# A change to a kernel

A Trainium2 kernel in raw Bass. Each change is traced through the code before it is run; then its result is given, and at the end why.

## The inputs

From the reference program:

~~~python
kernel_name = 'mk_seq_postln_d1_jaxref_r4_a4c088'
~~~

The reference program's inputs, by name, type and shape:

~~~text
L0_attn_hidden_states: float32 [2, 2048, 256]
L0_attn_w_qkv: float32 [1024, 256]
L0_attn_w_gated: float32 [512, 256]
L0_attn_w_proj: float32 [256, 512]
L0_attn_decay: float32 [8]
L0_ffn_w_gate: float32 [704, 256]
L0_ffn_w_up: float32 [704, 256]
L0_ffn_w_down: float32 [256, 704]
~~~

## The kernel

This version passes the check below. Parts that the changes do not touch are left out, as marked.

~~~python
from contextlib import ExitStack
import numpy as np
import concourse.bass as bass
from concourse import mybir
from concourse.alu_op_type import AluOpType as ALU
F32 = mybir.dt.float32
BF16 = mybir.dt.bfloat16
F32R = mybir.dt.float32r
U32 = mybir.dt.uint32
I32 = mybir.dt.int32
ACT = mybir.ActivationFunctionType
AX = mybir.AxisListType
P = 128
BATCH, SEQ, DM = 2, 2048, 256
QK, VD, HEADS = 256, 512, 8
DQ, DV = QK // HEADS, VD // HEADS
FF = 704
BLOCK = 16
KC = DM // P
CHUNKS = SEQ // P
TILES = BATCH * CHUNKS
PAIRS = QK // 2
GROUPS = 2
PER = HEADS // GROUPS
WIN = 2 * QK + 2 * VD
BANK = 512
GU = 2 * FF
GU_TILES = GU // P
VC = VD // P
FC = -(-FF // P)
F_AT = [min(P * c, FF - P) for c in range(FC)]
F_OLD = FC * P - FF
EPS = 1e-5
FP4_MAX, SCALE_MIN = 6.0, 1e-12
TIE_DOWN = 1.0 + 2.0 ** -22
EXPONENT = 0x7F800000
ROUNDER_BY, ROUNDER_FROM = 0.75 * 2.0 ** 22, 1.125 * 2.0 ** 22
FP4_STEPS = 5
RSQRT_GUESS = 0x5F3759DF
POW_STEPS = 2 + P.bit_length() - 1
POW_PITCH = 264
LOOP_FROM, LOOP_TO = 3, TILES // 2 - 1
PIECES = 2 * (LOOP_TO - LOOP_FROM)
W4 = GU_TILES * DM + KC * FF
PIECE = W4 // PIECES
assert PIECE * PIECES == W4 and PIECE % BLOCK == 0
NORMS = HEADS + 1
ZEROED = 6
LAST_PAIR = 4
NORM_STEPS = 14
def slot(h):
    return 2 * (h % PER) + h // PER
def retention_ffn(nc, x_tok, x_feat, w_in, w_proj, w_gu, w_down, decay, tables, eye, pow_dram, out):
    with ExitStack() as ctx:
        def sb(name, shape, dt=F32):
            return ctx.enter_context(nc.sbuf_tensor(name, shape, dt))
        def psum(name, shape):
            return ctx.enter_context(nc.psum_tensor(name, shape, F32))
        def sem(name):
            return ctx.enter_context(nc.semaphore(name))
        proj = psum("proj", [P, 3, BANK])
        turn = psum("turn", [P, BANK])
        score = psum("score", [P, 2, BANK])
        mixed = psum("mixed", [P, BANK])
        upd_y = psum("upd_y", [P, GROUPS * DV + DM])
        upd = upd_y[:, 0:GROUPS * DV].rearrange("p (g v) -> p g v", v=DV)
        y = upd_y[:, GROUPS * DV:]
        ident = sb("ident", [P, P])
        win_hi = sb("win_hi", [P, KC, WIN], F32R)
        win_lo = sb("win_lo", [P, KC, WIN], F32R)
        w4 = sb("w4", [P, W4])
        wgu_hi = sb("wgu_hi", [P, KC, GU], F32R)
        wgu_lo = sb("wgu_lo", [P, KC, GU], F32R)
        powers = sb("powers", [HEADS, POW_PITCH])
        dcol = sb("dcol", [HEADS, 1])
        dq = sb("dq", [P, GROUPS, P])
        inv_count = sb("inv_count", [P, NORMS])
        shared = sb("shared", [P, 7 * HEADS * P])
        def views(buffer, *shapes):
            parts, at = [], 0
            for shape in shapes:
                size = int(np.prod(shape))
                axes = "abc"[:len(shape)]
                dims = dict(zip(axes, shape))
                flat = buffer[:, at:at + size]
                parts.append(flat if len(shape) == 1 else flat.rearrange(f"p ({' '.join(axes)}) -> p {' '.join(axes)}", **dims))
                at += size
            return parts
        rot, vs, gate, gated, state_bd, ret, dmask = views(
            shared, (2, 2 * QK), (2, VD), (2, VD), (2, VD), (2, GROUPS, PER * DV), (HEADS, P), (HEADS, P))
        xf = sb("xf", [P, 2, KC, P])
        x_hi = sb("x_hi", [P, 2, KC, P], F32R)
        x_lo = sb("x_lo", [P, 2, KC, P], F32R)
        xt = sb("xt", [P, 2, DM])
        tab = sb("tab", [P, 2, 2, PAIRS])
        qk = sb("qk", [P, 2, 2, PAIRS])
        qk_cos = sb("qk_cos", [P, 2, 2, PAIRS])
        qk_sin = sb("qk_sin", [P, 2, 2, PAIRS])
        qkT = sb("qkT", [P, 2 * GROUPS, P])
        qdT = sb("qdT", [P, GROUPS, P])
# ... lines 101 to 118 left out
        resid = sb("resid", [P, 2, DM])
        x1 = sb("x1", [P, TILES, DM])
        def quantiser(name, cols, bufs, unit=None, rounder=None):
            unit = sb(name + "_unit", [P, bufs, cols]) if unit is None else unit
            rounder = sb(name + "_rounder", [P, bufs, cols]) if rounder is None else rounder
            return {"amax": sb(name + "_amax", [P, cols // BLOCK]), "inv": sb(name + "_inv", [P, cols // BLOCK]),
                    "scale": sb(name + "_scale", [P, bufs, cols // BLOCK]),
# ... lines 126 to 129 left out
        w_fp4 = quantiser("w", PIECE, 1)
        x_fp4 = quantiser("x", DM, 2)
        x_steps = sb("x_steps", [P, TILES, DM], BF16)
        x_scales = sb("x_scales", [P, TILES, DM // BLOCK])
        to_state = 2 * (2 * QK + 3 * VD)
        silu, h, hq, resid2, y_out, _, h_unit, h_rounder, xqT = views(
# ... lines 136 to 182 left out
        w4_down = w4[:, GU_TILES * DM:W4].rearrange("p (r k) -> p r k", k=FF)
        raw, wproj = views(x1[:].rearrange("p t k -> p (t k)"), (KC, WIN), (VC, DM))
        GU_COLS = [(BANK * j, min(BANK, GU - BANK * j)) for j in range(3)]
        G1 = FF - BANK
        U1 = BANK - G1
        GU_GROUPS = [(c, r, min(4, GU_TILES - r)) for c in range(KC) for r in range(0, GU_TILES, 4)]
        W_GROUPS = len(GU_GROUPS) + FC // 2
        W_FIRST = 3
# ... lines 191 to 193 left out
        def need(eng, s, value):
            if not (isinstance(value, int) and value <= 0):
                eng.wait_ge(s, value)
        def both_loops(eng, body, ffn_body, finish, turn_weights=None):
            first, last = 2 * LOOP_FROM, 2 * LOOP_TO
            for n in range(-2, first):
                body(n, n % 2, None)
            with eng.Fori(LOOP_FROM, LOOP_TO) as i:
                for b in range(2):
                    body(2 * i + b, b, 2 * i + b - first)
            for n in range(last, TILES):
                body(n, n % 2, None)
                if turn_weights is not None:
                    for group in range(W_FIRST) if n < TILES - 1 else range(W_FIRST, W_GROUPS):
                        turn_weights(group)
            ffn_body(-2, 0)
            ffn_body(-1, 1)
            for n in range(first):
                finish(n)
                ffn_body(n, n % 2)
            finish(first)
            with eng.Fori(LOOP_FROM, LOOP_TO) as i:
                for b in range(2):
                    ffn_body(2 * i + b, b)
            for n in range(last, TILES + 5):
                ffn_body(n, n % 2)
        def valid(n):
            return not isinstance(n, int) or 0 <= n < TILES
        def in_turn(n):
            return valid(n) and valid(n + 2)
        def carried(n):
            return valid(n) and valid(n + BATCH)
        def loads(n, b):
            return 16 * ((n - b) // 2 + 1) if isinstance(n, int) else 8 * (n - b) + 16
        block = ctx.enter_context(nc.Block())
        @block.sync
        def _(sp):
            def load_xf(c, b):
                n = 2 * c + b
                need(sp, x_hi_ready, n - 1)
                need(sp, x_lo_ready, n - 1)
                sp.dma_start(xf[:, b], xf_dram[c, b]).then_inc(ld_xf[b], 16)
            def load_xt(c, b):
                need(sp, resid_done, 2 * c + b - 1)
                sp.dma_start(xt[:, b], xt_dram[c, b]).then_inc(ld_xt[b], 16)
            def load_tab(c):
                need(sp, cos_done, 2 * c)
                need(sp, sin_done, 2 * c)
                sp.dma_start(tab[:], tab_dram[c]).then_inc(ld_tab, 16)
            load_xf(0, 0)
            sp.dma_start(dcol[:], decay.rearrange("(h a) -> h a", a=1)).then_inc(ld_decay, 16)
            load_xf(0, 1)
            load_tab(0)
            sp.dma_start(ident[:], eye).then_inc(ld_const, 16)
            sp.wait_ge(pow_step, POW_STEPS)
            sp.dma_start(pow_dram, powers[:].unsqueeze(1).to_broadcast([HEADS, P, POW_PITCH])).then_inc(pow_saved, 16)
            load_xf(1, 0)
            load_xf(1, 1)
            sp.wait_ge(pow_saved, 16)
            for g in range(GROUPS):
                src = bass.AP(tensor=pow_dram.tensor, offset=g * PER * P * POW_PITCH + P,
                             ap=[[POW_PITCH - 1, P], [P * POW_PITCH, PER], [1, P]])
                sp.dma_start(dmask[:].rearrange("p (j g) t -> p j g t", g=GROUPS)[:, :, g, :], src).then_inc(ld_mask, 16)
            for j in range(PER):
                src = bass.AP(tensor=pow_dram.tensor, offset=j * P * POW_PITCH + P + 1,
                             ap=[[0, DQ], [PER * P * POW_PITCH, GROUPS], [1, P]])
                sp.dma_start(dq[DQ * j:DQ * (j + 1)], src).then_inc(ld_mask, 16)
            for b in range(2):
                load_xt(0, b)
            sp.dma_start(wproj[:], w_proj.rearrange("(c p) n -> p c n", p=P)).then_inc(ld_proj, 16)
            sp.dma_start(w4_gu, w_gu.rearrange("(r p) k -> p r k", p=P)).then_inc(ld_w4, 16)
            sp.dma_start(w4_down, w_down.rearrange("(r p) k -> p r k", p=P)).then_inc(ld_w4, 16)
            load_tab(1)
            with sp.Fori(1, CHUNKS - 1) as c:
                load_xf(c + 1, 0)
                load_xf(c + 1, 1)
                load_xt(c, 0)
                load_tab(c + 1)
                load_xt(c, 1)
            for b in range(2):
                load_xt(CHUNKS - 1, b)
            def store(c, b):
                sp.wait_ge(out_ready, 2 * c + b + 1)
                sp.dma_start(out_dram[c, b], y_out[:, b]).then_inc(stored[b], 16)
            with sp.Fori(0, CHUNKS) as c:
                for b in range(2):
                    store(c, b)
            for b in range(2):
                sp.wait_ge(stored[b], 16 * CHUNKS)
        @block.scalar
        def _(act):
# ... lines 285 to 287 left out
            def split_x(n, b):
                act.wait_ge(ld_xf[b], loads(n, b))
                need(act, g_done, n - 1)
                act.activation(x_hi[:, b], xf[:, b], ACT.Copy).then_inc(x_hi_ready, 1)
            def copy_gatedT(n):
                act.wait_ge(gated_turned, n + 1)
                need(act, y_done, n)
                need(act, gatedT_lo_ready, n)
                act.activation(gatedT_hi[:], turn[:], ACT.Copy)
                act.activation(gatedT[:], turn[:], ACT.Copy).then_inc(gatedT_ready, 1)
            def copy_last_gatedT(n):
                act.wait_ge(gated_turned, n + 1)
                act.wait_ge(y_done, n)
                act.activation(gatedT_hi[:], turn[:], ACT.Copy).then_inc(gatedT_ready, 1)
            def copy_qk(n):
                act.wait_ge(qk_done, n + 1)
                need(act, cos_done, n)
                need(act, sin_done, n)
                act.activation(qk[:].rearrange("p a b j -> p (a b j)"), proj[:, 0], ACT.Copy).then_inc(qk_copied, 1)
            def make_rounder(q, n, b):
                act.wait_ge(q["step"], FP4_STEPS * (n + 1))
                act.activation(q["rounder"][:, b], q["rounder"][:, b], ACT.Copy, bias=ROUNDER_FROM, scale=ROUNDER_BY).then_inc(q["rounder_ready"], 1)
            def copy_qkT(n):
                act.wait_ge(turned, n + 1)
                need(act, scores_done, n)
                need(act, qd_ready, n)
                act.activation(qkT[:].rearrange("p c t -> p (c t)"), turn[:], ACT.Copy).then_inc(qkT_ready, 1)
            def copy_v(n, b):
                act.wait_ge(v_done, n + 1)
                need(act, upd_done, n - 1)
                act.activation(vs[:, b], proj[:, 1], ACT.Copy).then_inc(v_copied, 1)
            def open_gate(n, b):
                act.wait_ge(g_done, n + 1)
                need(act, gated_ready, n - 1)
                act.activation(gate[:, b], proj[:, 2], ACT.Silu).then_inc(gate_ready, 1)
            def normalise_heads(n):
                act.wait_ge(joint_ready, n + 1)
                need(act, gated_ready, n)
                for k in range(HEADS):
                    cols = slice(DV * k, DV * (k + 1))
                    last = act.activation(normed[:, cols], mixed[:, cols], ACT.Identity, bias=shift[:, k:k + 1], scale=rstd[:, k:k + 1])
                last.then_inc(normed_done, 1)
            def scale_state(n, b):
                need(act, state_summed, n)
                if isinstance(n, int) and n == 0:
                    act.wait_ge(zeroed, ZEROED)
                    act.wait_ge(ld_mask, 16 * (GROUPS + PER))
# ... lines 335 to 337 left out
            def norm_x1(n, b):
                act.wait_ge(joint_ready, n + 3)
                act.activation(x1[:, n], resid[:, b], ACT.Identity, bias=shift[:, HEADS:NORMS], scale=rstd[:, HEADS:NORMS]).then_inc(x1_ready, 1)
            def place_state(n, b):
                act.wait_ge(state_summed, n + 1)
                act.wait_ge(out_done, n + 1)
                for j in range(PER):
                    rows = slice(DQ * j, DQ * (j + 1))
                    last = act.activation(state_bd[rows, b, :, DV * j:DV * (j + 1)], state[rows, b], ACT.Copy)
                last.then_inc(state_placed, 1)
            def body(n, b, piece):
                if in_turn(n - 2):
                    copy_gatedT(n - 2)
                if valid(n + 1):
                    copy_qk(n + 1)
                if valid(n + 2) and not (isinstance(n, int) and n < 0):
                    split_x(n + 2, b)
                if valid(n + 1):
                    copy_v(n + 1, 1 - b)
                if valid(n):
                    copy_qkT(n)
                if valid(n - 1):
                    normalise_heads(n - 1)
                if valid(n - 3):
                    norm_x1(n - 3, 1 - b)
                if carried(n):
                    scale_state(n, b)
                if carried(n - 1):
                    place_state(n - 1, 1 - b)
                if valid(n + 1):
                    open_gate(n + 1, 1 - b)
                if valid(n - 4):
                    make_rounder(x_fp4, n - 4, b)
                if piece is not None:
                    make_rounder(w_fp4, piece, 0)
                if isinstance(n, int) and n == 0:
                    act.wait_ge(ld_proj, 16)
                    act.activation(wproj_hi[:], wproj, ACT.Copy).then_inc(wproj_hi_ready, 1)
# ... lines 376 to 381 left out
            def turn_weights(group):
# ... lines 383 to 388 left out
                src = proj[:, group % 3]
                old = DM if c + 2 == FC else BANK
                act.activation(wdown_hi[:, c:c + 2].rearrange("p c n -> p (c n)")[:, 0:old], src[:, 0:old], ACT.Copy).then_inc(w_hi_ready, 1)
                if old < BANK:
                    act.activation(wdown_hi[F_OLD:P, c + 1], src[F_OLD:P, old:BANK], ACT.Copy).then_inc(w_hi_ready, 1)
            def split_xq(n, b):
                act.wait_ge(xT_done, n + 1)
                need(act, gu_done[2], n - 1)
                need(act, xq_lo_ready, n)
                act.activation(xq_hi[:, b].rearrange("p c t -> p (c t)"), turn[:, 0:DM], ACT.Copy)
                act.activation(xqT, turn[:, 0:DM], ACT.Copy).then_inc(xq_hi_ready, 1)
            def open_ffn(n, part):
                act.wait_ge(gu_done[part], n + 1)
                need(act, h_done[1], n)
                cols = (0, BANK) if part == 0 else (BANK, FF)
                act.activation(silu[:, cols[0]:cols[1]], proj[:, part, 0:cols[1] - cols[0]], ACT.Silu).then_inc(silu_done[part], 1)
            def split_h(n, b):
                act.wait_ge(hT_done, n + 1)
                need(act, z_done, n - 1)
                act.activation(hT_hi[:, b, 0:BANK], score[:, 0], ACT.Copy)
                act.activation(hT_hi[:, b, BANK:], score[:, 1, 0:FC * P - BANK], ACT.Copy).then_inc(hT_hi_ready, 1)
            def norm_out(n, b):
                act.wait_ge(pair_ready, n + 4 - b)
                need(act, stored[b], loads(n, b) - 16)
                act.activation(y_out[:, b], resid2[:, b], ACT.Identity, bias=pair["shift"][:, b:b + 1], scale=pair["rstd"][:, b:b + 1]).then_inc(out_ready, 1)
            def norm_last_x1(n, b):
                act.wait_ge(pair_ready, 2)
                act.activation(x1[:, n], resid[:, b], ACT.Identity, bias=pair["shift"][:, b:b + 1], scale=pair["rstd"][:, b:b + 1]).then_inc(x1_ready, 1)
            def ffn_body(n, b):
                if valid(n):
                    open_ffn(n, 0)
                if valid(n + 1):
                    split_xq(n + 1, 1 - b)
                if valid(n - 3):
                    split_h(n - 3, 1 - b)
                if valid(n):
                    open_ffn(n, 1)
                if valid(n - 1):
                    make_rounder(h_fp4, n - 1, 1 - b)
                if valid(n - 5) and b == 0:
                    norm_out(n - 6, 0)
                    norm_out(n - 5, 1)
                if isinstance(n, int) and n == LAST_PAIR:
                    for tile in (TILES - 2, TILES - 1):
                        norm_last_x1(tile, tile % 2)
            def finish(n):
                if n == 0:
                    copy_gatedT(TILES - 2)
                elif n == 1:
                    normalise_heads(TILES - 1)
                    norm_x1(TILES - 3, (TILES - 3) % 2)
                    make_rounder(x_fp4, TILES - 4, 0)
                elif n == 2:
                    copy_last_gatedT(TILES - 1)
                elif n == 3:
                    make_rounder(x_fp4, TILES - 3, 1)
                elif n == 6:
                    for tile in (TILES - 2, TILES - 1):
                        make_rounder(x_fp4, tile, tile % 2)
            both_loops(act, body, ffn_body, finish, turn_weights)
        @block.vector
        def _(dve):
            dve.memset(powers[:], 0.0).then_inc(zeroed, 1)
            dve.memset(state[:], 0.0).then_inc(zeroed, 1)
            dve.memset(state_bd[:], 0.0).then_inc(zeroed, 1)
            dve.memset(stats[:], 1.0).then_inc(zeroed, 1)
            dve.memset(inv_count[:, 0:HEADS], 1.0 / DV).then_inc(zeroed, 1)
            dve.memset(inv_count[:, HEADS:NORMS], 1.0 / DM).then_inc(zeroed, 1)
            dve.wait_ge(zeroed, ZEROED)
            dve.memset(powers[:, P:P + 1], 1.0).then_inc(pow_step, 1)
            dve.wait_ge(ld_decay, 16)
            dve.tensor_copy(powers[:, P + 1:P + 2], dcol[:]).then_inc(pow_step, 1)
            m, steps = 1, 2
            while m < P:
                dve.wait_ge(pow_step, steps)
                dve.tensor_scalar(powers[:, P + 1 + m:P + 1 + 2 * m], powers[:, P + 1:P + 1 + m], powers[:, P + m:P + m + 1],
                                  None, ALU.mult).then_inc(pow_step, 1)
                m, steps = 2 * m, steps + 1
            def rotate_cos(n, b):
                dve.wait_ge(qk_copied, n + 1)
                dve.wait_ge(ld_tab, loads(n, b))
                need(dve, rot_ready, n)
                dve.tensor_tensor(qk_cos[:], qk[:], tab[:, 0].unsqueeze(2).to_broadcast([P, 2, 2, PAIRS]), ALU.mult).then_inc(cos_done, 1)
            def rotate_sum(n, b):
                dve.wait_ge(cos_done, n + 1)
                dve.wait_ge(sin_done, n + 1)
                need(dve, turned, n - 1)
                need(dve, kd_ready, n - 1)
                half = rot[:, b].rearrange("p (w h o e) -> p w h o e", w=2, h=HEADS, o=2)
                part = lambda t, o: t[:, :, o].rearrange("p w (h e) -> p w h e", h=HEADS)
                dve.tensor_tensor(half[:, :, :, 0], part(qk_cos, 0), part(qk_sin, 1), ALU.subtract)
                dve.tensor_tensor(half[:, :, :, 1], part(qk_cos, 1), part(qk_sin, 0), ALU.add).then_inc(rot_ready, 1)
            def decay_scores(n):
                dve.wait_ge(scores_done, n + 1)
                if isinstance(n, int) and n == 0:
                    dve.wait_ge(ld_mask, 16 * (GROUPS + PER))
                need(dve, out_done, n)
                dve.tensor_tensor(ret[:].rearrange("p h t -> p (h t)"), score[:].rearrange("p a t -> p (a t)"),
                                  dmask[:].rearrange("p h t -> p (h t)"), ALU.mult).then_inc(ret_ready, 1)
            def add_resid(n, b):
                dve.wait_ge(y_done, n + 1)
                dve.wait_ge(ld_xt[b], loads(n, b))
                need(dve, x1_ready, n - 1)
                dve.tensor_tensor(resid[:, b], y, xt[:, b], ALU.add).then_inc(resid_done, 1)
            def resid_stats(n, b):
                dve.wait_ge(resid_done, n + 1)
                dve.bn_stats(stats[:, HEADS], resid[:, b]).then_inc(resid_stats_done, 1)
            def head_stats(n):
                dve.wait_ge(out_done, n + 1)
                for k in range(HEADS):
                    last = dve.bn_stats(stats[:, k], mixed[:, DV * k:DV * (k + 1)])
                last.then_inc(head_stats_done, 1)
            def sum_state(n, b):
                dve.wait_ge(upd_done, n + 1)
                dve.wait_ge(state_scaled, n + 1)
                need(dve, state_placed, n - 1)
                dve.tensor_tensor(state[:, b], state_s[:], upd, ALU.add).then_inc(state_summed, 1)
            def mean_sums(st, t, step):
                dve.tensor_tensor(t["msum"][:], st[:, :, 1], st[:, :, 4], ALU.add)
                dve.tensor_tensor(t["mdif"][:], st[:, :, 1], st[:, :, 4], ALU.subtract)
                dve.tensor_tensor(t["m2"][:], st[:, :, 2], st[:, :, 5], ALU.add).then_inc(step, 1)
            def mean_parts(counts, t, step, done):
                dve.wait_ge(step, done + 1)
                dve.tensor_scalar(t["mean"][:], t["msum"][:], 0.5, None, ALU.mult)
                dve.scalar_tensor_tensor(t["rsq"][:], t["mdif"][:], 0.25, t["mdif"][:], ALU.mult, ALU.mult)
                dve.tensor_tensor(t["m2"][:], t["m2"][:], counts, ALU.mult).then_inc(step, 1)
            def variance(t, step, done):
                dve.wait_ge(step, done + 2)
                dve.scalar_tensor_tensor(t["var"][:], t["rsq"][:], EPS, t["m2"][:], ALU.add, ALU.add).then_inc(step, 1)
            def guess_shift(t, step, done):
                dve.wait_ge(step, done + 3)
                dve.tensor_scalar(t["rstd"][:].bitcast(U32), t["var"][:].bitcast(U32), 1, None, ALU.logical_shift_right).then_inc(step, 1)
            def guess(t, step, done):
                dve.wait_ge(step, done + 4)
                dve.tensor_scalar(t["rstd"][:].bitcast(I32), t["rstd"][:].bitcast(I32), -1.0, float(RSQRT_GUESS), ALU.mult, ALU.add).then_inc(step, 1)
            def newton_square(k, t, step, done):
                dve.wait_ge(step, done + 3 * k + 5)
                dve.tensor_tensor(t["rsq"][:], t["rstd"][:], t["rstd"][:], ALU.mult).then_inc(step, 1)
            def newton_product(k, t, step, done):
                dve.wait_ge(step, done + 3 * k + 6)
                dve.scalar_tensor_tensor(t["rsq"][:], t["rsq"][:], -0.5, t["var"][:], ALU.mult, ALU.mult).then_inc(step, 1)
            def newton_update(k, t, step, done):
                dve.wait_ge(step, done + 3 * k + 7)
                dve.scalar_tensor_tensor(t["rstd"][:], t["rsq"][:], 1.5, t["rstd"][:], ALU.add, ALU.mult).then_inc(step, 1)
            def newton(k, t, step, done):
                newton_square(k, t, step, done)
                newton_product(k, t, step, done)
                newton_update(k, t, step, done)
            joint = {"msum": msum, "mdif": mdif, "m2": m2, "mean": mean, "var": var, "rstd": rstd, "rsq": rsq}
            def joint_free(n):
                if valid(n):
                    dve.wait_ge(head_stats_done, n + 1)
                if valid(n - 2):
                    dve.wait_ge(resid_stats_done, n - 1)
                need(dve, normed_done, n if valid(n) else TILES)
                need(dve, x1_ready, n - 2)
            def joint_shift(n):
                dve.wait_ge(joint_step, NORM_STEPS * (n + 1))
                dve.scalar_tensor_tensor(shift[:], mean[:], -1.0, rstd[:], ALU.mult, ALU.mult).then_inc(joint_ready, 1)
            def block_max(q, src, n):
                dve.tensor_reduce(q["amax"][:], over_blocks(src), AX.X, ALU.max, apply_absolute_value=True).then_inc(q["step"], 1)
            def block_scale(q, n, scale):
                need(dve, q["ready"], n + 1 - q["bufs"])
                dve.wait_ge(q["step"], FP4_STEPS * n + 1)
                dve.tensor_scalar(scale, q["amax"][:], 1.0 / FP4_MAX, SCALE_MIN, ALU.mult, ALU.max)
                dve.tensor_scalar(q["inv"][:], q["amax"][:], TIE_DOWN / FP4_MAX, SCALE_MIN * TIE_DOWN, ALU.mult, ALU.max).then_inc(q["step"], 1)
            def block_inverse(q, n):
                dve.wait_ge(q["step"], FP4_STEPS * n + 2)
                dve.reciprocal(q["inv"][:], q["inv"][:]).then_inc(q["step"], 1)
            def block_unit(q, src, n, b):
                dve.wait_ge(q["step"], FP4_STEPS * n + 3)
                dve.tensor_tensor(over_blocks(q["unit"][:, b]), over_blocks(src), spread(q["inv"][:]), ALU.mult).then_inc(q["step"], 1)
            def block_exponent(q, n, b):
                dve.wait_ge(q["step"], FP4_STEPS * n + 4)
                dve.tensor_scalar(q["rounder"][:, b].bitcast(U32), q["unit"][:, b].bitcast(U32), EXPONENT, None, ALU.bitwise_and).then_inc(q["step"], 1)
            def body(n, b, piece):
                heads, x, w = valid(n - 1), valid(n - 4), piece is not None
                w_src = w4[:, bass.ds(piece * PIECE, PIECE)] if w else None
                t = (joint, joint_step, NORM_STEPS * (n - 1))
                if heads:
                    head_stats(n - 1)
                joined = heads or valid(n - 3)
                if joined:
                    joint_free(n - 1)
                    mean_sums(stats, joint, joint_step)
                    mean_parts(inv_count[:], *t)
                    variance(*t)
                if x:
                    block_scale(x_fp4, n - 4, x_scales[:, n - 4])
                if joined:
                    guess_shift(*t)
                    guess(*t)
                if x:
                    block_inverse(x_fp4, n - 4)
                if joined:
                    for k in range(3):
                        newton(k, *t)
                    joint_shift(n - 1)
                if carried(n - 1):
                    sum_state(n - 1, 1 - b)
                if valid(n + 1):
                    rotate_cos(n + 1, 1 - b)
                    rotate_sum(n + 1, 1 - b)
                if x:
                    block_unit(x_fp4, x1[:, n - 4], n - 4, b)
                if valid(n):
                    decay_scores(n)
                if x:
                    block_exponent(x_fp4, n - 4, b)
                if w:
                    block_max(w_fp4, w_src, piece)
                if valid(n - 3) and valid(n):
                    dve.wait_ge(x1_ready, n - 2)
                if valid(n - 2) and valid(n):
                    add_resid(n - 2, b)
                if w:
                    block_scale(w_fp4, piece, w_fp4["scale"][:, 0])
                if valid(n - 3) and valid(n):
                    block_max(x_fp4, x1[:, n - 3], n - 3)
                if w:
                    block_inverse(w_fp4, piece)
                if valid(n - 2) and valid(n):
                    resid_stats(n - 2, b)
                if w:
                    block_unit(w_fp4, w_src, piece, 0)
                    block_exponent(w_fp4, piece, 0)
                if isinstance(n, int) and n == 0:
                    dve.wait_ge(wproj_hi_ready, 1)
                    dve.tensor_tensor(wproj_lo[:], wproj, wproj_hi[:].bitcast(F32), ALU.subtract).then_inc(wproj_lo_ready, 1)
                if isinstance(n, int) and n == 2 * LOOP_FROM - 1:
                    dve.wait_ge(ld_w4, 32)
            for j in range(WIN // BANK):
# ... lines 621 to 623 left out
            def turn_weights(group):
# ... lines 625 to 632 left out
                src = proj[:, group % 3]
                old = DM if c + 2 == FC else BANK
                flat = lambda t: t[:, c:c + 2].rearrange("p c n -> p (c n)")[:, 0:old]
                last = dve.tensor_tensor(flat(wdown_lo), src[:, 0:old], flat(wdown_hi).bitcast(F32), ALU.subtract)
# ... lines 637 to 641 left out
            def split_h0(n, b):
                dve.wait_ge(hT_hi_ready, n + 1)
                need(dve, z_done, n - 1)
                dve.tensor_tensor(hT_lo[:, b, 0:BANK], score[:, 0], hT_hi[:, b, 0:BANK].bitcast(F32), ALU.subtract)
            def split_h1(n, b):
                dve.tensor_tensor(hT_lo[:, b, BANK:], score[:, 1, 0:FC * P - BANK], hT_hi[:, b, BANK:].bitcast(F32),
                                  ALU.subtract).then_inc(hT_lo_ready, 1)
            def add_out(n, b):
                dve.wait_ge(z_done, n + 1)
                if isinstance(n, int) and n == 0:
                    dve.wait_ge(x1_ready, TILES)
                need(dve, out_ready, n - 1)
                dve.tensor_tensor(resid2[:, b], mixed[:, 0:DM], x1[:, n], ALU.add).then_inc(resid2_done, 1)
            def out_stats(n, b):
                dve.wait_ge(resid2_done, n + 1)
                dve.bn_stats(stats2[:, b], resid2[:, b]).then_inc(stats2_done, 1)
            def last_stats(n, b):
                dve.wait_ge(resid_done, n + 1)
                dve.bn_stats(stats2[:, b], resid[:, b]).then_inc(stats2_done, 1)
            def pair_step_of(n):
                return pair, pair_step, NORM_STEPS // 2 * (n + 1)
            def pair_free(n):
                dve.wait_ge(stats2_done, n + 3)
                need(dve, out_ready, n - 1)
            def pair_shift(n):
                dve.wait_ge(pair_step, NORM_STEPS // 2 * (n + 3))
                dve.scalar_tensor_tensor(pair["shift"][:], pair["mean"][:], -1.0, pair["rstd"][:], ALU.mult, ALU.mult).then_inc(pair_ready, 2)
            def gate_up0(n):
                dve.wait_ge(silu_done[1], n + 1)
                dve.wait_ge(gu_done[1], n + 1)
                need(dve, h_fp4["step"], FP4_STEPS * n)
                dve.tensor_tensor(h[:, 0:U1], proj[:, 1, G1:BANK], silu[:, 0:U1], ALU.mult).then_inc(h_done[0], 1)
            def gate_up1(n):
                dve.wait_ge(gu_done[2], n + 1)
                dve.tensor_tensor(h[:, U1:FF], proj[:, 2, 0:FF - U1], silu[:, U1:FF], ALU.mult).then_inc(h_done[1], 1)
            def apply_gate(n, b):
                dve.wait_ge(normed_done, n + 1)
                dve.wait_ge(gate_ready, n + 1)
                dve.tensor_tensor(gated[:, b], normed[:], gate[:, b], ALU.mult).then_inc(gated_ready, 1)
            def split_gated(n):
                dve.wait_ge(gatedT_ready, n + 1)
                dve.tensor_tensor(gatedT_lo[:], turn[:], gatedT_hi[:].bitcast(F32), ALU.subtract).then_inc(gatedT_lo_ready, 1)
            def round_x1(n, b):
                dve.wait_ge(x_fp4["rounder_ready"], n + 1)
                dve.tensor_tensor(x_fp4["unit"][:, b], x_fp4["unit"][:, b], x_fp4["rounder"][:, b], ALU.add).then_inc(x_fp4["rounded"], 1)
                dve.wait_ge(x_fp4["rounded"], n + 1)
                dve.tensor_tensor(x_steps[:, n], x_fp4["unit"][:, b], x_fp4["rounder"][:, b], ALU.subtract).then_inc(x_fp4["ready"], 1)
            def max_x1(n):
                dve.wait_ge(x1_ready, n + 1)
                block_max(x_fp4, x1[:, n], n)
            def ffn_body(n, b):
                last_pair = isinstance(n, int) and n == LAST_PAIR
                out, quant, norm = valid(n - 5), valid(n - 1), last_pair or (valid(n - 5) and b == 0)
                x = {2: TILES - 3, LAST_PAIR + 1: TILES - 2}.get(n) if isinstance(n, int) else None
                if norm:
                    pair_step_at = pair_step_of(n - 5)
                early = norm or (out and not quant)
                if last_pair:
                    add_resid(TILES - 1, 1)
                elif early:
                    add_out(n - 5, 1 - b)
                if valid(n - 3) and not quant:
                    split_h0(n - 3, 1 - b)
                    split_h1(n - 3, 1 - b)
                if quant:
                    for done in h_done:
                        dve.wait_ge(done, n)
                    block_max(h_fp4, h[:], n - 1)
                if x is not None:
                    max_x1(x)
                if last_pair:
                    last_stats(TILES - 1, 1)
                elif norm:
                    out_stats(n - 5, 1 - b)
                if quant:
                    block_scale(h_fp4, n - 1, h_fp4["scale"][:, 1 - b])
                if x is not None:
                    block_scale(x_fp4, x, x_scales[:, x])
                if norm:
                    pair_free(n - 5)
                    mean_sums(stats2, pair, pair_step)
                if quant:
                    block_inverse(h_fp4, n - 1)
                if x is not None:
                    block_inverse(x_fp4, x)
                if norm:
                    mean_parts(inv_count[:, HEADS:NORMS].to_broadcast([P, 2]), *pair_step_at)
                if out and not early:
                    add_out(n - 5, 1 - b)
                if quant:
                    block_unit(h_fp4, h[:], n - 1, 1 - b)
                if x is not None:
                    block_unit(x_fp4, x1[:, x], x, x % 2)
                if norm:
                    variance(*pair_step_at)
                elif out:
                    out_stats(n - 5, 1 - b)
                if quant:
                    block_exponent(h_fp4, n - 1, 1 - b)
                if x is not None:
                    block_exponent(x_fp4, x, x % 2)
                if norm:
                    guess_shift(*pair_step_at)
                    guess(*pair_step_at)
                    newton_square(0, *pair_step_at)
                if valid(n):
                    gate_up0(n)
                if norm:
                    newton_product(0, *pair_step_at)
                if valid(n):
                    gate_up1(n)
                if norm:
                    newton_update(0, *pair_step_at)
                if valid(n - 3) and quant:
                    split_h0(n - 3, 1 - b)
                if norm:
                    newton_square(1, *pair_step_at)
                if valid(n - 3) and quant:
                    split_h1(n - 3, 1 - b)
                if norm:
                    newton_product(1, *pair_step_at)
                    newton_update(1, *pair_step_at)
                    newton(2, *pair_step_at)
                    pair_shift(n - 5)
            def finish(n):
                if n == 0:
                    body(TILES, 0, None)
                elif n == 1:
                    apply_gate(TILES - 1, (TILES - 1) % 2)
                elif n == 2:
                    add_resid(TILES - 2, 0)
                    round_x1(TILES - 4, 0)
                    split_gated(TILES - 1)
                elif n == 3:
                    last_stats(TILES - 2, 0)
                elif n == 4:
                    round_x1(TILES - 3, 1)
                elif n == 6:
                    tile, b = TILES - 1, (TILES - 1) % 2
                    max_x1(tile)
                    block_scale(x_fp4, tile, x_scales[:, tile])
                    block_inverse(x_fp4, tile)
                    block_unit(x_fp4, x1[:, tile], tile, b)
                    block_exponent(x_fp4, tile, b)
            both_loops(dve, body, ffn_body, finish, turn_weights)
        @block.gpsimd
        def _(pool):
            def rotate_sin(n, b):
                pool.wait_ge(qk_copied, n + 1)
                pool.wait_ge(ld_tab, loads(n, b))
                need(pool, rot_ready, n)
                for w in range(2):
                    last = pool.tensor_tensor(qk_sin[:, w], qk[:, w], tab[:, 1, w].unsqueeze(1).to_broadcast([P, 2, PAIRS]), ALU.mult)
                last.then_inc(sin_done, 1)
            def decay_k(n, b):
                pool.wait_ge(rot_ready, n + 1)
                need(pool, upd_done, n)
                weight = dmask[:, :, P - 1].rearrange("p (j g) -> p g j", g=GROUPS)
                for g in range(GROUPS):
                    last = pool.tensor_tensor(kd[:, P * g:P * (g + 1)].rearrange("p (j d) -> p j d", d=DQ),
                                              rot[:, b, QK + P * g:QK + P * (g + 1)].rearrange("p (j d) -> p j d", d=DQ),
                                              weight[:, g].unsqueeze(2).to_broadcast([P, PER, DQ]), ALU.mult)
                last.then_inc(kd_ready, 1)
            def decay_q(n):
                pool.wait_ge(qkT_ready, n + 1)
                if isinstance(n, int) and n == 0:
                    pool.wait_ge(ld_mask, 16 * (GROUPS + PER))
                need(pool, out_done, n)
                pool.tensor_tensor(qdT[:], qkT[:, 0:GROUPS], dq[:], ALU.mult).then_inc(qd_ready, 1)
            def split_gated(n):
                pool.wait_ge(gatedT_ready, n + 1)
                need(pool, y_done, n)
                pool.tensor_tensor(gatedT_lo[:], gatedT[:], gatedT_hi[:].bitcast(F32), ALU.subtract).then_inc(gatedT_lo_ready, 1)
            def apply_gate(n, b):
                pool.wait_ge(normed_done, n + 1)
                pool.wait_ge(gate_ready, n + 1)
                need(pool, gated_turned, n - 1)
                pool.tensor_tensor(gated[:, b], normed[:], gate[:, b], ALU.mult).then_inc(gated_ready, 1)
            def round_fp4(q, n, b):
                pool.wait_ge(q["rounder_ready"], n + 1)
                pool.tensor_tensor(q["unit"][:, b], q["unit"][:, b], q["rounder"][:, b], ALU.add).then_inc(q["rounded"], 1)
                pool.wait_ge(q["rounded"], 2 * n + 1)
                pool.tensor_tensor(q["unit"][:, b], q["unit"][:, b], q["rounder"][:, b], ALU.subtract).then_inc(q["rounded"], 1)
            def rescale(q, dst, n, b):
                pool.wait_ge(q["rounded"], 2 * n + 2)
                pool.tensor_tensor(over_blocks(dst), over_blocks(q["unit"][:, b]), spread(q["scale"][:, b]), ALU.mult).then_inc(q["ready"], 1)
            def round_x1(n, b):
                pool.wait_ge(x_fp4["rounder_ready"], n + 1)
                pool.tensor_tensor(x_fp4["unit"][:, b], x_fp4["unit"][:, b], x_fp4["rounder"][:, b], ALU.add).then_inc(x_fp4["rounded"], 1)
                pool.wait_ge(x_fp4["rounded"], n + 1)
                pool.tensor_tensor(x_steps[:, n], x_fp4["unit"][:, b], x_fp4["rounder"][:, b], ALU.subtract).then_inc(x_fp4["ready"], 1)
            def split_x(n, b):
                pool.wait_ge(x_hi_ready, n + 1)
                need(pool, g_done, n - 1)
                pool.tensor_tensor(x_lo[:, b], xf[:, b], x_hi[:, b].bitcast(F32), ALU.subtract).then_inc(x_lo_ready, 1)
            def round_w4(piece):
                round_fp4(w_fp4, piece, 0)
                rescale(w_fp4, w4[:, bass.ds(piece * PIECE, PIECE)], piece, 0)
            def body(n, b, piece):
                if valid(n + 1):
                    rotate_sin(n + 1, 1 - b)
                if in_turn(n - 2):
                    split_gated(n - 2)
                if valid(n):
                    decay_q(n)
                if valid(n + 2) and not (isinstance(n, int) and n < 0):
                    split_x(n + 2, b)
                if valid(n - 1):
                    apply_gate(n - 1, 1 - b)
                if carried(n):
                    decay_k(n, b)
                if valid(n - 4):
                    round_x1(n - 4, b)
                if piece is not None:
                    round_w4(piece)
            split_x(0, 0)
            split_x(1, 1)
            def rescale_x(n, b):
                pool.wait_ge(x_fp4["ready"], n + 1)
                need(pool, xT_done, n - 1)
                pool.tensor_tensor(over_blocks(xq[:, b]), over_blocks(x_steps[:, n]), spread(x_scales[:, n]), ALU.mult).then_inc(xq_ready, 1)
            def split_xq(n, b):
                pool.wait_ge(xq_hi_ready, n + 1)
                need(pool, gu_done[2], n - 1)
                pool.tensor_tensor(xq_lo[:, b].rearrange("p c t -> p (c t)"), xqT,
                                   xq_hi[:, b].rearrange("p c t -> p (c t)").bitcast(F32), ALU.subtract).then_inc(xq_lo_ready, 1)
            def ffn_body(n, b):
                if valid(n + 2):
                    rescale_x(n + 2, b)
                if valid(n + 1):
                    split_xq(n + 1, 1 - b)
                if valid(n - 1):
                    round_fp4(h_fp4, n - 1, 1 - b)
                    need(pool, hT_done, n - 2)
                    rescale(h_fp4, hq[:, 1 - b], n - 1, 1 - b)
            def finish(n):
                if n == 0:
                    split_gated(TILES - 2)
                elif n == 6:
                    for tile in (TILES - 2, TILES - 1):
                        round_x1(tile, tile % 2)
            both_loops(pool, body, ffn_body, finish)
        @block.tensor
        def _(pe):
            def accumulate(dst, parts):
                for k, (lhs, rhs) in enumerate(parts):
                    last = pe.matmul(dst, lhs, rhs, start=k == 0, stop=k == len(parts) - 1)
                return last
            def wide(dst, lhs_hi, lhs_lo, rhs_hi, rhs_lo, cols):
                return accumulate(dst, [(lhs[:, c], rhs[:, c, cols]) for lhs, rhs in
                                        ((lhs_hi, rhs_hi), (lhs_hi, rhs_lo), (lhs_lo, rhs_hi)) for c in range(KC)])
            def project(n, b, part, done):
                if isinstance(n, int) and n == 0:
                    pe.wait_ge(win_lo_ready, part + 1)
                wide(proj[:, part], x_hi[:, b], x_lo[:, b], win_hi, win_lo, slice(BANK * part, BANK * (part + 1))).then_inc(done, 1)
            def project_qk(n, b):
                pe.wait_ge(x_lo_ready, n + 1)
                need(pe, qk_copied, n)
                project(n, b, 0, qk_done)
            def project_v(n, b):
                need(pe, v_copied, n)
                project(n, b, 1, v_done)
            def project_gate(n, b):
                need(pe, gate_ready, n)
                project(n, b, 2, g_done)
            def turn_qk(n, b):
                pe.wait_ge(rot_ready, n + 1)
                need(pe, gatedT_ready, n - 1)
                for m in range(2 * GROUPS):
                    last = pe.transpose(turn[:, P * m:P * (m + 1)], rot[:, b, P * m:P * (m + 1)], ident[:])
                last.then_inc(turned, 1)
            def scores(n):
                pe.wait_ge(qkT_ready, n + 1)
                need(pe, ret_ready, n)
                for turn_no, j in enumerate((0, 2, 1, 3)):
                    if turn_no >= 2:
                        pe.wait_ge(rowtile_done, 2 * n + turn_no - 1)
                    rows = slice(DQ * j, DQ * (j + 1))
                    for g in range(GROUPS):
                        at = slot(PER * g + j) % 4
                        last = pe.matmul(score[:, j // 2, P * at:P * (at + 1)], qkT[rows, GROUPS + g], qkT[rows, g],
                                         start=True, stop=True)
                    if turn_no < 2:
                        last.then_inc(rowtile_done, 1)
                last.then_inc(scores_done, 1)
            def mix(n, b):
                pe.wait_ge(qd_ready, n + 1)
                need(pe, state_placed, n - 1)
                need(pe, normed_done, n)
                for g in range(GROUPS):
                    pe.matmul(mixed[:, PER * DV * g:PER * DV * (g + 1)], qdT[:, g], state_bd[:, b, g],
                              start=g == 0, stop=False, skip_group_check=True)
# ... lines 934 to 949 left out
            def turn_gated(n, b):
                pe.wait_ge(gated_ready, n + 1)
                if isinstance(n, int) and n >= TILES - 2:
                    pe.wait_ge(xq_hi_ready, 1 if n == TILES - 2 else 3)
                for c in range(VC):
                    last = pe.transpose(turn[:, P * c:P * (c + 1)], gated[:, b, P * c:P * (c + 1)], ident[:])
                last.then_inc(gated_turned, 1)
            def project_out(n):
                pe.wait_ge(gatedT_lo_ready, n + 1)
                if isinstance(n, int) and n == 0:
                    pe.wait_ge(wproj_lo_ready, 1)
                need(pe, resid_done, n)
                pe.wait_ge(state_summed, n + 2 if not isinstance(n, int) else min(n + 2, TILES - BATCH))
                accumulate(y, [(t[:, P * c:P * (c + 1)], w[:, c]) for t, w in
                               ((gatedT_hi, wproj_hi), (gatedT_hi, wproj_lo), (gatedT_lo, wproj_hi)) for c in range(VC)]).then_inc(y_done, 1)
            def body(n, b, piece):
                if in_turn(n - 2):
                    turn_gated(n - 2, b)
                if valid(n + 1):
                    project_qk(n + 1, 1 - b)
                if valid(n + 1):
                    project_v(n + 1, 1 - b)
                if valid(n):
                    turn_qk(n, b)
                if valid(n + 1):
                    project_gate(n + 1, 1 - b)
                if valid(n):
                    scores(n)
                if valid(n - 2) and valid(n):
                    project_out(n - 2)
                if valid(n):
                    mix(n, b)
                if carried(n):
                    update(n, b)
            pe.wait_ge(ld_const, 16)
            def turn_weights(group):
# ... lines 986 to 990 left out
                if group < len(GU_GROUPS):
                    c, r, count = GU_GROUPS[group]
                    for m in range(count):
                        last = pe.transpose(proj[:, group % 3, P * m:P * (m + 1)], w4_gu[:, r + m, P * c:P * (c + 1)], ident[:])
                else:
                    c = 2 * (group - len(GU_GROUPS))
                    for m in range(2):
# ... lines 998 to 1001 left out
            def gate_up(n, b, j):
                lo, width = GU_COLS[j]
                if j == 0:
                    pe.wait_ge(xq_lo_ready, n + 1)
                    if isinstance(n, int) and n == 0:
                        pe.wait_ge(w_lo_ready, W_GROUPS)
                need(pe, silu_done[0] if j == 0 else h_done[0] if j == 1 else h_done[1], n)
                wide(proj[:, j, 0:width], xq_hi[:, b], xq_lo[:, b], wgu_hi, wgu_lo, slice(lo, lo + width)).then_inc(gu_done[j], 1)
            def turn_h(n, b):
                pe.wait_ge(h_fp4["ready"], n + 1)
                need(pe, hT_lo_ready, n)
                for c in range(FC):
                    last = pe.transpose(score[:, c // 4, P * (c % 4):P * (c % 4 + 1)], hq[:, b, F_AT[c]:F_AT[c] + P], ident[:])
                last.then_inc(hT_done, 1)
            def turn_xq(n, b):
                pe.wait_ge(xq_ready, n + 1)
                if isinstance(n, int) and n in (0, 1, 3):
                    pe.wait_ge(*{0: (qkT_ready, TILES), 1: (gatedT_ready, TILES - 1), 3: (gatedT_lo_ready, TILES)}[n])
                need(pe, xq_hi_ready, n)
# ... lines 1021 to 1023 left out
            def down(n, b):
                pe.wait_ge(hT_lo_ready, n + 1)
                need(pe, resid2_done, n)
                accumulate(mixed[:, 0:DM], [(t[:, b, P * c:P * (c + 1)], w[:, c]) for t, w in
                                            ((hT_hi, wdown_hi), (hT_hi, wdown_lo), (hT_lo, wdown_hi)) for c in range(FC)]).then_inc(z_done, 1)
            def ffn_body(n, b):
                if valid(n):
                    gate_up(n, b, 0)
                if valid(n + 1):
                    turn_xq(n + 1, 1 - b)
                if valid(n - 3):
                    turn_h(n - 3, 1 - b)
                if valid(n):
                    gate_up(n, b, 1)
                    gate_up(n, b, 2)
                if valid(n - 4):
                    down(n - 4, b)
            def finish(n):
                if n == 0:
                    turn_gated(TILES - 2, 0)
                elif n == 1:
                    project_out(TILES - 2)
                elif n == 2:
                    turn_gated(TILES - 1, 1)
                elif n == 3:
                    project_out(TILES - 1)
            both_loops(pe, body, ffn_body, finish, turn_weights)
def xpos_tables():
# ... lines 1052 to 1054 left out
    inv_freq = (1.0 / 10000.0 ** (pair / PAIRS)).astype(np.float32)
    angle = (pos[:, None] * inv_freq[None, :]).astype(np.float64)
    scale = scale_vec[None, :] ** (pos[:, None].astype(np.float64) / 512.0)
    by = (scale * DQ ** -0.5, 1.0 / scale)
    return np.stack([np.stack([f(angle) * s for s in by], 1) for f in (np.cos, np.sin)], 1).astype(np.float32)
def kernel(L0_attn_hidden_states, L0_attn_w_qkv, L0_attn_w_gated, L0_attn_w_proj, L0_attn_decay,
# ... lines 1061 to 1079 left out
    args = [nc.dram_tensor(f"in_{k}", v.shape, F32, kind="ExternalInput").ap() for k, v in ins.items()]
    pow_dram = nc.dram_tensor("pow_dram", (HEADS, P, POW_PITCH), F32, kind="Internal").ap()
    out = nc.dram_tensor("out", x.shape, F32, kind="ExternalOutput").ap()
# ... lines 1083 to 1086 left out
~~~

## The check

Each version is built for the chip and then run in the instruction-level simulator with its race detector on. The run must end, and the outputs must be finite and agree with the reference within bounds. A version can fail by a data race, a semaphore race, a deadlock, NaN or inf, wrong values, a read of memory that it has not written, or a refusal by the build. The simulator fills memory that was never written with NaN and refuses most reads of bytes that still belong to an earlier tile. The race detector takes semaphore waits and drains, with what follows from them, as order. Queue order serves between TensorE's matmuls and transposes, except in the row-tile case below; on another engine it does not order a compute instruction's write after an earlier compute instruction's read, whatever the distance. It also counts as data races, when nothing orders them, two engines on one PSUM bank and 32-partition quadrant, reads included; two matmuls from different row tiles of one tiling mode into one bank and quadrant; and two Pool instructions in which different Q7 cores both read or both write the same 16 partitions, the cores being counted from each operand's start partition. A wait on an engine's compute instruction covers its earlier compute instructions. Most reads of SBUF or PSUM bytes last written under another tensor's name are refused, padding included.

## Change 1, to the kernel above

~~~diff
--- before.py
+++ after.py
@@ -46,7 +46,7 @@
 assert PIECE * PIECES == W4 and PIECE % BLOCK == 0
 NORMS = HEADS + 1
 ZEROED = 6
-LAST_PAIR = 4
+LAST_PAIR = 3
 NORM_STEPS = 14
 def slot(h):
     return 2 * (h % PER) + h // PER
@@ -442,9 +442,8 @@
                     copy_last_gatedT(TILES - 1)
                 elif n == 3:
                     make_rounder(x_fp4, TILES - 3, 1)
-                elif n == 6:
-                    for tile in (TILES - 2, TILES - 1):
-                        make_rounder(x_fp4, tile, tile % 2)
+                elif n >= 5:
+                    make_rounder(x_fp4, TILES - 7 + n, (TILES - 7 + n) % 2)
             both_loops(act, body, ffn_body, finish, turn_weights)
         @block.vector
         def _(dve):
@@ -692,9 +691,10 @@
             def ffn_body(n, b):
                 last_pair = isinstance(n, int) and n == LAST_PAIR
                 out, quant, norm = valid(n - 5), valid(n - 1), last_pair or (valid(n - 5) and b == 0)
-                x = {2: TILES - 3, LAST_PAIR + 1: TILES - 2}.get(n) if isinstance(n, int) else None
+                x = {2: TILES - 3, LAST_PAIR + 1: TILES - 2, LAST_PAIR + 2: TILES - 1}.get(n) if isinstance(n, int) else None
+                pair_end = -1 if last_pair else n - 5
                 if norm:
-                    pair_step_at = pair_step_of(n - 5)
+                    pair_step_at = pair_step_of(pair_end)
                 early = norm or (out and not quant)
                 if last_pair:
                     add_resid(TILES - 1, 1)
@@ -718,7 +718,7 @@
                 if x is not None:
                     block_scale(x_fp4, x, x_scales[:, x])
                 if norm:
-                    pair_free(n - 5)
+                    pair_free(pair_end)
                     mean_sums(stats2, pair, pair_step)
                 if quant:
                     block_inverse(h_fp4, n - 1)
@@ -762,7 +762,7 @@
                     newton_product(1, *pair_step_at)
                     newton_update(1, *pair_step_at)
                     newton(2, *pair_step_at)
-                    pair_shift(n - 5)
+                    pair_shift(pair_end)
             def finish(n):
                 if n == 0:
                     body(TILES, 0, None)
@@ -776,13 +776,10 @@
                     last_stats(TILES - 2, 0)
                 elif n == 4:
                     round_x1(TILES - 3, 1)
+                elif n == 5:
+                    round_x1(TILES - 2, 0)
                 elif n == 6:
-                    tile, b = TILES - 1, (TILES - 1) % 2
-                    max_x1(tile)
-                    block_scale(x_fp4, tile, x_scales[:, tile])
-                    block_inverse(x_fp4, tile)
-                    block_unit(x_fp4, x1[:, tile], tile, b)
-                    block_exponent(x_fp4, tile, b)
+                    round_x1(TILES - 1, 1)
             both_loops(dve, body, ffn_body, finish, turn_weights)
         @block.gpsimd
         def _(pool):
@@ -877,9 +874,6 @@
             def finish(n):
                 if n == 0:
                     split_gated(TILES - 2)
-                elif n == 6:
-                    for tile in (TILES - 2, TILES - 1):
-                        round_x1(tile, tile % 2)
             both_loops(pool, body, ffn_body, finish)
         @block.tensor
         def _(pe):
~~~

### Trace

**Step 1, the hunks in order.**
- `LAST_PAIR` goes from 4 to 3. The statistics of tiles 30 and 31 (`add_resid(31)`, `last_stats(31)`, the `pair` chain, `norm_last_x1`) move from `ffn_body(4, 0)` to `ffn_body(3, 1)`. This touches `resid[:, 1]`, `stats2`, `pair`, `x1[:, 30:32]`, and the `upd_y` bank as a read.
- Scalar `finish`: the pair of `make_rounder` calls at 6 becomes tile 30 at 5 and tile 31 at 6.
- Vector `ffn_body`: `x` maps 2 to tile 29, 4 to tile 30, 5 to tile 31. `pair_end` is -1 for the last pair, else n-5.
- `pair_free` and `pair_shift` take `pair_end`.
- Vector `finish`: 5 does `round_x1(30, 0)`, 6 does `round_x1(31, 1)`; the quantising of tile 31 leaves `finish(6)`.
- Pool `finish(6)` is removed.

**Step 2, pair counts.** TILES = 32, `first` = 6, `last` = 30. A pair adds 14 to `pair_step`: sums, parts, variance, shift, guess, and 9 Newton steps. At n=3, `pair_step_of(-1)` gives 7*0 = 0, and `pair_shift(-1)` waits for 7*2 = 14. At n=6 (b=0), `pair_end` = 1 gives 14 and the final wait is 28. A middle trip n=16 has pair_end 11, base 84 = 6 earlier pairs * 14; the earlier pairs are n=3, 6, 8, 10, 12, 14, which is six. The last, n=36, has pair_end 31, base 224, against 1 + 15 (n=6..34) = 16 earlier pairs, 224. These agree. `pair_ready` is 2 after n=3 and 4 after n=6; `norm_out(0,0)` and `norm_out(1,1)` both wait for 4.

**Step 3, stats2.** `pair_free(-1)` waits for `stats2_done` 2: `last_stats(30, 0)` in `finish(3)`, then `last_stats(31, 1)` in `ffn_body(3)`. At n=6, it waits for 4: `out_stats(0)` at n=5 and `out_stats(1)` at n=6. Can `out_stats(0)` overwrite `stats2[:, 0]` under `mean_sums`? `mean_parts` waited for `pair_step` 1, which `mean_sums`' last instruction raises, so no.

**Step 4, does `add_resid(31, 1)` at n=3 deadlock?** It waits for `y_done` 32, from PE `finish(3)`, ahead of PE `ffn_body(3)`. `project_out(31)` needs `gatedT_lo_ready` 32 (Vector `finish(2)`), `resid_done` 31 (also `finish(2)`), and `state_summed` 30. PE must first finish `ffn_body(2)`: `gate_up(2, j)` needs silu and h counts of 2, from n=1; `turn_xq(3)` needs `xq_ready` 4, from Pool at n=1, and `gatedT_lo_ready` 32. `turn_gated(31)` needs `gated_ready` 32 (Vector `finish(1)`) and `xq_hi_ready` 3 (Scalar n=1). Nothing needs Vector n=3. The part of `turn_xq` left out stays unchanged and is not judged.

The other waits: `ld_xt[1]` at 16*16 = 256 is reached, since its load waits only for `resid_done` 30; `x1_ready` 30 comes from Scalar `finish(1)`. That wait also protects `resid[:, 1]` from the `norm_x1(29)` read. The Vector read by `resid_stats(29)` is covered by `joint_free(31)`, which waits for `resid_stats_done` 30.

**Step 5, the `upd_y` bank.** Could PE write the bank while Vector reads `y` at the new place? After `project_out(31)`, the printed FFN matmuls write `proj`, `turn`, `score` and `mixed`. The read waits for `y_done` 32, the bank's last write. The bank is quiet.

**Step 6, Scalar at n=3.** `norm_last_x1` waits for `pair_ready` 2 after `open_ffn(3)`, `split_xq(4)`, `split_h(0)` and `make_rounder(h_fp4, 2)`. Vector reaches `pair_shift` after gates that need `silu_done` 4, and `split_h0(0)` that needs `hT_hi_ready` 1. Both come before `norm_last_x1` in Scalar's queue. `turn_h(0)` needs Pool's h result from n=1. No cycle.

The next overwrite of `pair` is at n=6. Is it ordered after Scalar's reads? `add_out(0)` at n=5 waits `x1_ready` 32, which both reads raise. Closed.

**Step 7, tile 30's quantisation.** At n=4, `max_x1(30)` waits for `x1_ready` 31, from Scalar n=3. The x step count runs 150 to 155. `block_scale` needs `ready` 30+1-2 = 29: tile 28 was rounded in Vector `finish(2)`. This frees `unit[:, 0]` and `rounder[:, 0]`. `amax` and `inv` are single: tile 29's exponent waited for step 149, so its scale, inverse and unit instructions are done before `block_max(30)`.

Scalar `finish(5)` waits for 5*31 = 155, and tile 30%2 = 0 selects buffer 0. Vector `finish(5)` waits for `rounder_ready` 31. Scalar gets there after `ffn_body(4)`, whose inputs come from PE and Vector n=4 or earlier. PE `down(0)` needs `hT_lo_ready` 1, raised at Vector n=3. It progresses.

**Step 8, tile 31.** At n=5, `max_x1(31)` waits for `x1_ready` 32; steps run 155 to 160. Can `block_max(31)`'s increment meet Scalar's wait for 155? Vector has already waited for `rounder_ready` 31 in `finish(5)`, after that wait passed. `block_scale(31)` needs `ready` 30, tile 29 in `finish(4)`. Scalar `finish(6)` waits for 160 with tile 31, b=1; Vector `finish(6)` waits for `rounder_ready` 32. Scalar `ffn_body(5)` needs PE `down` nowhere, and PE `down(1)` needs `resid2_done` 1 from Vector n=5. No cycle.

**Step 9, in-place hazards of the moved rounding.** `round_x1(30)` rewrites `unit[:, 0]` on Vector, while `block_exponent(30)` read it earlier on the same engine. Vector's DRAIN is not a data fence, as the Trainium skill says (VectorE: DVE Perf Modes). Here `rounder_ready` 31 followed step 155, raised by that exponent instruction, so the read is complete. The subtract waits for `rounded` 31, and with tiles 28, 29 and 30 all rounded on Vector and 0 to 27 on Pool, the count matches; tile 31 waits for 32.

**Step 10, the Pool block removed.** Pool's `rescale_x(30)` runs at n=28 and reads `x_steps[:, 30]` and `x_scales[:, 30]` after `ready` 31, raised by Vector after the rounding. `rescale_x(31)` waits for 32. The scale write precedes the step increment and is covered by the same chain. `rescale_x(8)`, the first after the removed block, waits for `ready` 9 of its own. No other Pool access leaned on the removed waits; the h buffers carry `rounder_ready`, `rounded` and `hT_done`.

**Step 11, ordering dropped at n=4.** Vector n=4 no longer starts with `add_resid(31)`, but the same waits now stand earlier in that queue, so later instructions are covered more strongly. At n=5, `norm` is False (b=1), and `add_out(0)` with `out_stats(0)` runs as `out`, mixing with tile 31 on disjoint buffers. Operands are those of existing Vector forms: float32 inputs in SBUF with BF16 output.

**Step 12, weighing.** No fault was found. The riskiest access is tile 31's reuse of `amax`, `unit[:, 1]` and `rounder[:, 1]` at n=5; `need(dve, q["ready"], n + 1 - q["bufs"])` at 30 and tile 30's `rounder_ready` wait close it. The forecast is a pass, with small doubt for the unprinted lines.

Verdict before the run: it passes the check (chance of passing: 93 in 100).

### Result

The version passed the check.

## Why change 1 passed

A near version failed with a semaphore race:

~~~text
SemaphoreRace: Pool (I-2904) increments semaphore 106:x_rounded from 31 to 32 and is not ordered after DVE (I-2093)'s wait for it >= 31, which can be met by DVE (I-2091) (incremented it to 31) and also by this update: on hardware the wait may pass after either.
~~~

From that version to this one (the hunks that bear on the fault; 5 others are left out):

~~~diff
--- before.py
+++ after.py
@@ -777,12 +777,8 @@
                 elif n == 4:
                     round_x1(TILES - 3, 1)
+                elif n == 5:
+                    round_x1(TILES - 2, 0)
                 elif n == 6:
-                    tile, b = TILES - 1, (TILES - 1) % 2
-                    max_x1(tile)
-                    block_scale(x_fp4, tile, x_scales[:, tile])
-                    block_inverse(x_fp4, tile)
-                    block_unit(x_fp4, x1[:, tile], tile, b)
-                    block_exponent(x_fp4, tile, b)
-                    round_x1(TILES - 2, 0)
+                    round_x1(TILES - 1, 1)
             both_loops(dve, body, ffn_body, finish, turn_weights)
         @block.gpsimd
@@ -879,6 +875,4 @@
                 if n == 0:
                     split_gated(TILES - 2)
-                elif n == 6:
-                    round_x1(TILES - 1, 1)
             both_loops(pool, body, ffn_body, finish)
         @block.tensor
~~~

The place most easily broken is `x_fp4["rounded"]`, which `round_x1` raises and then tests with `wait_ge(x_fp4["rounded"], n + 1)`. Any increment that is ordered neither after that wait nor after the increments it counts could stand in for the one it means.

In the near version, Vector's `finish(6)` issued `block_exponent` for tile 31 before `round_x1(TILES - 2, 0)`. That exponent released Scalar's tile 31 rounder, whose `rounder_ready` 32 released Pool's `round_x1(TILES - 1, 1)`. No link in that chain passes through Vector's increment to 31 or its wait for 31, so Pool's increment from 31 to 32 is the one the message reports.

Here Vector rounds both tiles: `round_x1(TILES - 2, 0)` in `finish(5)` and `round_x1(TILES - 1, 1)` in `finish(6)`. The increment to 32 comes from the queue that already passed the wait for 31. Tile 31's `max_x1` in `ffn_body(5)` also follows that wait, so even `rounder_ready` 32 now depends on it.

The passing kernel before the change rounded tiles 30 and 31 both on Pool, in order. Its earlier step from Vector's tile 29 to Pool's tile 30 was ordered, since tile 30's exponent followed Vector's `finish(4)`.

The deciding rule, that a wait must not be open to being met by one increment and also, in its place, by another that is not ordered after the wait, is the message's.

On a chip. No chip run of this version is shown, and a pass in the simulator leaves that open.

The trace in hindsight. The forecast was right. Steps 8 and 9 decided it: step 8 places tile 31's quantising after Vector's `rounder_ready` 31 wait, and step 9 puts tiles 28 to 31 on Vector. Step 9 recounts `rounded` but never asks whether another increment could meet the wait for 31, so the near version's risk is closed only in part.

Step 8 is false in "Scalar `ffn_body(5)` needs PE `down` nowhere": `split_h(2)` there has `need(act, z_done, n - 1)`, a wait for `z_done` 1, raised by `down(0)` at PE n=4. That still makes no cycle.

Step 4 set the left-out part of `turn_xq` aside; the pass settles that doubt for the simulator.

To carry over. When the last rounds of a counted semaphore move between engines, check for each wait that the next increment is ordered after that wait or after the increments it counts, beyond checking that the totals agree.
